# A change to a kernel

A Trainium2 kernel in Tile for eight cores. Each change is traced through the code before it is run; then its result is given, and at the end why.

## The inputs

From the reference program:

~~~python
kernel_name = 'mk_xattn_ffn_d2_seqx_r8_2553f0'
~~~

The reference program's inputs, by name, type and shape, before any split over the cores:

~~~text
x: bfloat16 [16, 64, 256]
ctx_512: bfloat16 [16, 64, 64]
L0_ffn_router_w: bfloat16 [8, 256]
L0_ffn_gate_w: bfloat16 [8, 512, 256]
L0_ffn_up_w: bfloat16 [8, 512, 256]
L0_ffn_down_w: bfloat16 [8, 256, 512]
L1_xattn_Wq: bfloat16 [2048, 256]
L1_xattn_w_kc_q: bfloat16 [16, 128, 192]
L1_xattn_w_kc_kv: bfloat16 [16, 128, 64]
L1_xattn_W_qr: bfloat16 [16, 192, 64]
L1_xattn_W_kr: bfloat16 [16, 64, 64]
L1_xattn_Wo: bfloat16 [256, 2048]
L1_ffn_weight: bfloat16 [256, 256]
L1_ffn_scale: bfloat16 [256]
L1_ffn_expert_masks: bfloat16 [32, 256, 256]
L1_ffn_router_w: bfloat16 [32, 256]
~~~

## The kernel

This version passes the check below. Parts that the changes do not touch are left out, as marked.

~~~python
import numpy as np
from concourse import mybir
F = mybir.dt.float32
B = mybir.dt.bfloat16
H = mybir.dt.float16
ALU = mybir.AluOpType
ACT = mybir.ActivationFunctionType
AX = mybir.AxisListType
EPS = 1e-5
RND = 1536.0
I16 = mybir.dt.int16
C8 = ("core_a", "core_b", "hbm")
GROUPS = [list(range(8))]
def input_shard_spec():
    return {
        "x": (C8, None, None),
        "ctx_512": (C8, None, None),
        "L0_ffn_gate_w": (C8, None, None),
        "L0_ffn_up_w": (C8, None, None),
        "L0_ffn_down_w": (C8, None, None),
        "L1_xattn_Wq": (C8, None),
        "L1_xattn_w_kc_q": (C8, None, None),
        "L1_xattn_w_kc_kv": (C8, None, None),
        "L1_xattn_W_qr": (C8, None, None),
        "L1_xattn_W_kr": (C8, None, None),
        "L1_xattn_Wo": (None, C8),
        "L1_ffn_expert_masks": (C8, None, None),
    }
def _tables():
    ident = np.eye(128, dtype=np.float16)
    sel = np.zeros((128, 2, 2, 2, 64), np.float16)
    for kk in range(4):
        for half in range(2):
            for g in range(4):
                sel[32 * kk + kk * 8 + half * 4 + g, half, g // 2, g % 2, :] = 1
    s32 = np.arange(64, dtype=np.float32)
    def rope(dim):
        inv = (1.0 / 10000.0 ** (np.arange(0, dim, 2, dtype=np.float32) / dim)).astype(np.float32)
        f = s32[:, None] * inv[None, :]
        return np.repeat(np.sin(f), 2, axis=-1), np.repeat(np.cos(f), 2, axis=-1)
    sq, cq = rope(192)
    sk, ck = rope(64)
    c2 = np.zeros((128, 128), np.float16)
    c2[0:64, 0:64] = ck
    c2[64:128, 0:64] = ck
    sk2 = sk.copy()
    sk2[:, :32] *= -1
    c2[0:64, 64:128] = sk2
    c2[64:128, 64:128] = sk2
    rq = np.zeros((96, 2, 2, 2, 2, 64), np.float16)
    rq[:, 0, :, 0] = cq[:, :96].T[:, None, None, :]
    rq[:, 0, :, 1] = cq[:, 96:].T[:, None, None, :]
    rq[:, 1, :, 0] = sq[:, 96:].T[:, None, None, :]
    rq[:, 1, :, 1] = -sq[:, :96].T[:, None, None, :]
    cen = np.full((128, 2, 257), -1.0 / 256.0, np.float16)
    for c in range(2):
        cen[np.arange(128), c, c * 128 + np.arange(128)] += 1
    cen[:, :, 256] = 1.0 / 256.0
    return ident, sel.reshape(128, 512), c2, rq.reshape(96, 1024), cen.reshape(128, 514)
def kernel(tc, ins, outs):
    nc = tc.nc
    with nc.allow_low_precision(reason="fp16/bf16 operands"):
        with tc.sbuf_pool(name="sb", bufs=1) as p, tc.sbuf_pool(name="wk", bufs=3) as wk, \
                tc.psum_pool(name="pa", bufs=4) as pa, tc.psum_pool(name="pb", bufs=3) as pb, \
                tc.psum_pool(name="ph", bufs=1) as ph:
            ET = mybir.EngineType
            with tc.manual_schedule(engines={ET.PE, ET.DVE, ET.Activation, ET.Pool, ET.SP}):
                _emit(tc, ins, outs, p, wk, pa, pb, ph)
SCHEDULE = """
wpos/V/- rwp/PE/A trp/PE/A xcp/PE/A rwpx/S/- pos/V/- wneg/V/- wop1/PE/A xcpx/S/- neg/V/- trpx/V/- wop0/PE/B
ap1/PE/B trq/PE/B lgp/PE/A wop0x/S/- kvp/PE/A dp0/PE/B ap0/PE/A trqx/S/- gate0/PE/B lgpx/V/- up0/PE/A wop1x/S/-
mx8/V/- gate1/PE/A ap1x/S/- up1/PE/B nv1/V/- ga/V/- e8/S/- dT0/V/- rl0/S/- cw/V/- ap0x/V/- r20/S/- gate2/PE/B
rcs/V/- rl1/S/- ua/V/- comb/V/- diag0/G/- r21/S/- act0/V/- vp/PE/A up2/PE/B mm0/V/- rl2/S/- act1/V/- gate3/PE/A
vpx/S/- r22/S/- rl3/S/- vv0/V/- mp/PE/A mm1/V/- up3/PE/B ys0/G/- gate4/PE/A r23/S/- rv0/V/- act2/V/- vv1/V/-
rl4/S/- mpx/S/- tm0/G/- up4/PE/B mm2/V/- dp3/PE/A r24/S/- act3/V/- gate5/PE/B rl5/S/- rv1/V/- diag2/G/- tm1/G/-
vv2/V/- T0/PE/A mm3/V/- dT3/S/- rv2/V/- qt0/V/- up5/PE/A ys1/G/- vv3/V/- dp1/PE/B dp2/PE/B gate6/PE/A T1/PE/A
tm2/G/- act4/V/- r25/S/- dT2/S/- wsend/G/- rv3/V/- dT1/S/- up6/PE/B act5/V/- mm4/V/- gate7/PE/B ys2/G/- mm5/V/-
rl6/S/- r26/S/- qt1/V/- D0/PE/B tm3/G/- vv4/V/- vv5/V/- rl7/S/- T2/PE/A diag3/G/- act6/V/- y0/S/- D1/PE/A rv4/V/-
qt2/V/- mm6/V/- T3/PE/A ys3/G/- qt3/V/- rv5/V/- vv6/V/- kvT/S/- tm4/G/- up7/PE/B r27/S/- D2/PE/B act7/V/- T4/PE/A
rv6/V/- D3/PE/B y1/S/- tm5/G/- qt4/V/- mm7/V/- r1p/PE/A T5/PE/A ys4/G/- vv7/V/- tm6/G/- qt5/V/- D4/PE/A y4/S/-
T6/PE/B D5/PE/A rv7/V/- tm7/V/- T7/PE/A qt6/V/- qt7/V/- diag1/G/- ys6/G/- D6/PE/A y3/S/- y2/S/- y6/S/- D7/PE/B
K00/PE/B K21/PE/B K41/PE/A ys5/G/- wtp/PE/A ys7/G/- y5/V/- KM00/V/- K61/PE/A K01/PE/B KM41/V/- mk1/PE/A y7/S/-
KM01/S/- K40/PE/B wts/V/- KM61/S/- wm1/V/- mk0/PE/A x2send/G/- K60/PE/B heat_a/PE/- x2p/PE/A heat_b/PE/- KM60/V/-
KM40/S/- wm0/V/- mk3/PE/A h2t/V/- hp/PE/B heat_c/PE/- sq2/S/- K20/PE/B rw1T/S/- hT/V/- wm3/V/- Q5/PE/A Q4/PE/A
Q2/PE/B qb5/S/- Q6/PE/A KM21/V/- KM20/S/- qb4/V/- qc5/V/- qc4/V/- Q7/PE/B qs4/V/- Q3/PE/A rs2/G/- qb2/S/- qs5/G/-
qb6/S/- qc2/V/- S4/PE/B qs6/G/- we0/G/- qb7/S/- qs2/V/- Q1/PE/A qc6/V/- S5/PE/- qb3/S/- qc7/V/- qb1/S/- Q0/PE/B
mean2/V/- S6/PE/A qs7/V/- nx2/V/- S2/PE/B qc3/V/- qs3/G/- qc1/V/- qb0/S/- nx3/V/- NX2/PE/- qc0/V/- qs0/V/-
S3/PE/- NX3/PE/- nx1/V/- exp2/S/- S7/PE/A sm2/V/- nx4/V/- S0/PE/A rsm2/V/- qs1/G/- En2/G/- exp3/S/- sm3/V/-
S1/PE/- nx0/V/- rsm3/V/- NX1/PE/- En3/G/- NX4/PE/- exp1/S/- exp4/S/- sm1/V/- NX0/PE/- rsm1/V/- sm4/V/- exp0/S/-
wfs0/G/- ep2/PE/B ep3/PE/B En1/G/- ET2/S/- ET3/S/- cp3/PE/A sm0/V/- cp2/PE/B rsm4/V/- rsm0/V/- En0/V/- ep1/PE/A
mk2/PE/A ep0/PE/B we1/G/- cT3/S/- En4/V/- ET1/V/- ET0/V/- ao3/PE/- cT2/S/- ep4/PE/B cp1/PE/A ET4/V/- cp0/PE/B
cp4/PE/A xc2/V/- xc2u/G/- ao2/PE/- cT1/S/- wm2/V/- ao1/PE/- cT0/S/- ao0/PE/- cT4/S/- ao4/PE/- wfs1/G/-
"""
class _Ops:
    def __init__(self):
        self.ops = {}
    def add(self, name, eng, fn, deps=(), reads=(), alloc=(), rel=0.0, boost=0.0):
        assert name not in self.ops
        self.ops[name] = fn
    def issue(self, engines, bank):
        for item in SCHEDULE.split():
            name, e, b = item.split("/")
            bank[0] = b
            self.ops.pop(name)(engines[e])
        assert not self.ops
def _emit(tc, ins, outs, p, wk, pa, pb, ph):
    nc = tc.nc
    V, S, G, T = nc.vector, nc.scalar, nc.gpsimd, nc.tensor
    out = outs[0]
    id_np, sel_np, c2_np, rq_np, cen_np = _tables()
    id_d = nc.inline_tensor(id_np, name="tab_id")
    sel_d = nc.inline_tensor(sel_np, name="tab_sel")
    c2_d = nc.inline_tensor(c2_np, name="tab_k")
    cen_d = nc.inline_tensor(cen_np, name="tab_cen")
    rq_d = nc.inline_tensor(rq_np, name="tab_q")
    cnt = [0]
    def sb(shape, dt, name):
        cnt[0] += 1
        return p.tile(shape, dt, name=name, tag=f"{name}_{cnt[0]}")
    def w(shape, dt, name, tag=None):
        return wk.tile(shape, dt, name=name, tag=tag or name)
    def psA(shape, dt, name):
        return pa.tile(shape, dt, name=name, tag="A")
    def psB(shape, dt, name):
        return pb.tile(shape, dt, name=name, tag="B")
    def exchange(dst, stream):
        return tc.collective(replica_groups=GROUPS, shared_outs=[dst], sems=1, stream=stream)
    def send(cc, dst, src, kw=dict(repeat="R p f -> S p R f")):
        cc.remote_dma_broadcast_einops(dst, src, remote_sem=cc.sems[0], **kw)
        cc.wait_inc(cc.sems[0], 16, acquire=[dst])
    D = nc.sync.dma_start
    x = sb([128, 256], B, "x")
    D(out=x[:], in_=ins["x"][:].rearrange("b s d -> (b s) d"))
    ctx = sb([128, 2, 64], B, "ctx")
    cin = ins["ctx_512"][:].rearrange("b s d -> s b d")
    S.dma_start(out=ctx[0:64], in_=cin)
    identt = sb([128, 128], H, "ident")
    D(out=identt[:], in_=id_d[:])
    ident = identt[:]
    S.dma_start(out=ctx[64:128], in_=cin)
    wraw = {}
    for nm in ("gate", "up"):
        t = sb([128, 4, 256], B, nm + "_raw")
        D(out=t[:], in_=ins[f"L0_ffn_{nm}_w"][0].rearrange("(c p) d -> p c d", p=128))
        wraw[nm] = t
    sel = sb([128, 512], H, "sel")
    D(out=sel[:], in_=sel_d[:])
    wqr = sb([96, 2, 2, 64], B, "wqr")
    for half in range(2):
        D(out=wqr[:, half], in_=ins["L1_xattn_W_qr"][:, half * 96:(half + 1) * 96, :].rearrange("h q r -> q h r"))
    t = sb([128, 2, 512], B, "down_raw")
    D(out=t[:], in_=ins["L0_ffn_down_w"][0].rearrange("(c p) d -> p c d", p=128))
    wraw["down"] = t
    wkr = sb([64, 2, 64], B, "wkr")
    D(out=wkr[:], in_=ins["L1_xattn_W_kr"][:].rearrange("h d r -> d h r"))
    wq = sb([128, 2, 256], B, "wq")
    D(out=wq[:], in_=ins["L1_xattn_Wq"][:].rearrange("(h k) d -> k h d", k=128))
    kcq = sb([128, 2, 192], B, "kcq")
    D(out=kcq[:], in_=ins["L1_xattn_w_kc_q"][:].rearrange("h k q -> k h q"))
    kckv = sb([128, 2, 64], B, "kckv")
    D(out=kckv[:], in_=ins["L1_xattn_w_kc_kv"][:].rearrange("h k d -> k h d"))
    wo = sb([128, 2, 256], B, "wo")
# ... lines 163 to 181 left out
    hot = ph.tile([128, 512], F, name="hot", tag="hot")
    def heat(n, t=hot):
        for _ in range(n):
            T.matmul(t[:], lhsT=hz[:, 0:128], rhs=hz[:], start=True, stop=True)
# ... lines 186 to 189 left out
    V.memset(ones[:], 1.0)
    nm = sb([128, 32], H, "nm")
    V.memset(nm[:], 0.0)
    ctxz = sb([64, 2, 2, 4, 4, 4, 8], H, "ctxz")
    V.memset(ctxz[:], 0.0)
    VB = sb([128, 2, 8, 2, 9], H, "VB")
# ... lines 196 to 202 left out
    NW = 1218
    wsend = sb([128, NW], H, "wsend")
    wall_ = sb([128, 8, NW], H, "wall_")
    cc1 = exchange(rcv[:], "x1")
# ... lines 207 to 217 left out
    KB = sb([128, 2, 2, 4, 64], H, "KB")
# ... lines 219 to 252 left out
    def abs_sum(i, nmw):
        junk = w([128, 1024], B, "junk", "act")
        S.activation(junk[:], wraw[nmw][:].rearrange("p a c -> p (a c)"), ACT.Abs, accum_out=cols[:, i:i + 1])
# ... lines 256 to 270 left out
    def mean_abs(c0, c1_):
        totp = psB([128, 3], F, "totp")
        T.matmul(totp[:, c0:c1_], lhsT=ones[:], rhs=cols[:, c0:c1_], start=True, stop=True)
        return totp
    def thresholds(totp, c0, c1_):
        V.tensor_scalar(bw[:, c0:c1_], totp[:, c0:c1_], 1.0 / 131072.0, EPS, ALU.mult, ALU.max)
        V.tensor_scalar(th[:, c0:c1_], bw[:, c0:c1_], 0.5, None, ALU.mult)
        V.tensor_scalar(nth[:, c0:c1_], bw[:, c0:c1_], -0.5, None, ALU.mult)
    for pr in range(2):
        for kk in (2 * pr, 2 * pr + 1):
            V.tensor_reduce(nm[:, kk * 8:kk * 8 + 8], Sb[kk][:].rearrange("p h g t -> p (h g) t"), axis=AX.X, op=ALU.max, negate=True)
        nm4 = sb([128, 4, 32], H, "nm4")
        V.tensor_copy(nm4[:], nm[:].unsqueeze(1).to_broadcast([128, 4, 32]))
        if pr == 1:
            totp = mean_abs(0, 3)
# ... lines 286 to 303 left out
    def compare(i, nmw):
        raw = wraw[nmw][:].rearrange("p a c -> p (a c)")
        pos = w([128, 1024], B, "pos", "rl")
        neg = w([128, 1024], B, "neg", "r2")
        V.tensor_scalar(pos[:], raw, th[:, i:i + 1], None, ALU.is_gt)
        V.tensor_scalar(neg[:], raw, nth[:, i:i + 1], None, ALU.is_lt)
        tern[nmw] = (pos, neg)
    wT = {}
    def transpose_weight(nmw):
        wt = sb([128, 1024], B, nmw + "T")
        pos, neg = tern[nmw]
        for j in range(2):
            wp = psB([128, 512], F, "wp")
            for c in range(4):
                o = c * 256 + j * 128
                T.matmul(wp[:, c * 128:(c + 1) * 128], lhsT=pos[:, o:o + 128], rhs=identb[:], start=True, stop=False)
                T.matmul(wp[:, c * 128:(c + 1) * 128], lhsT=neg[:, o:o + 128], rhs=nident[:], start=False, stop=True)
            S.copy(wt[:, j * 512:(j + 1) * 512], wp[:])
        wT[nmw] = wt
    def transpose_down():
        wt = sb([128, 4, 258], H, "downT")
        pos, neg = tern["down"]
        for ic in range(4):
            wp = psB([128, 257], F, "wp")
            for hc in range(2):
                o = hc * 512 + ic * 128
                T.matmul(wp[:], lhsT=pos[:, o:o + 128], rhs=cen[:, hc], start=hc == 0, stop=False)
                T.matmul(wp[:], lhsT=neg[:, o:o + 128], rhs=ncen[:, hc], start=False, stop=hc == 1)
            S.copy(wt[:, ic, 0:257], wp[:])
        wT["down"] = wt
# ... lines 334 to 355 left out
    def centre(a, b_, name):
        xs = sb([128, 256], F, name)
        sm_ = sb([128, 1], F, name + "sm")
        V.tensor_tensor_reduce(out=xs[:], in0=a, in1=b_, scale=1.0, scalar=0.0, op0=ALU.add, op1=ALU.add, accum_out=sm_[:])
        nmn = sb([128, 1], F, name + "nm")
        V.tensor_scalar(nmn[:], sm_[:], -1.0 / 256.0, None, ALU.mult)
        return xs, nmn
    def rstd(xc_, name, up=1.0):
        ssq = sb([128, 1], F, name + "sq")
        jk = w([128, 256], F, "sqj", "qb")
        S.activation(jk[:], xc_, ACT.Square, accum_out=ssq[:])
        ve = sb([128, 1], F, name + "ve")
        rs = sb([128, 1], F, name + "rs")
        def finish():
            G.tensor_scalar(ve[:], ssq[:], 1.0 / 256.0, EPS / (up * up), ALU.mult, ALU.add)
            G.tensor_tensor(rs[:], ve[:], nhalf[:], ALU.pow)
        return rs, finish
# ... lines 373 to 381 left out
    UP = 64.0
# ... lines 383 to 401 left out
    G.memset(y[:, :, 257:258], 0.0)
    G.memset(wsend[:, 1217:1218], 0.0)
    rcf = rcv[:, :, 256:258].bitcast(F).rearrange("p r o -> p (r o)")
    ga = sb([128, 8], F, "ga")
    ua = sb([128, 8], F, "ua")
    wqrT = sb([128, 192], B, "wqrT")
    wkrT = sb([128, 64], B, "wkrT")
# ... lines 409 to 411 left out
    lg = sb([128, 8], F, "lg")
    mx8 = sb([128, 8], F, "mx8")
    nv1 = sb([128, 1], F, "nv1")
    e8 = sb([128, 8], F, "e8")
    cw = sb([128, 8], F, "cw")
    cs = sb([128, 1], F, "cs")
    rcs = sb([128, 1], F, "rcs")
    comb = sb([128, 8], F, "comb")
    diag = sb([128, 8, 128], H, "diag")
    def Aall(c, r, lo, n):
        return wall_[:, r, c * 384 + lo:c * 384 + lo + n]
    P = _Ops()
    cls = [None]
    f = {}
    X1_AT = 3.1
    def op(name, eng, deps=(), reads=(), alloc=(), rel=0.0, boost=0.0):
        def reg(fn):
            P.add(name, eng, fn, deps, reads, alloc, rel, boost)
            return fn
        return reg
    def copy(e, o_, i_):
        (S.copy if e is S else V.tensor_copy)(o_, i_)
    def psP(shape, dt, name):
        return (psA if cls[0] == "A" else psB)(shape, dt, name)
    def pair(name, pe, ev, mk, out_, view=lambda t: t, deps=()):
        def go(e):
            f[name] = mk()
        P.add(name, {"PE": pe}, go, deps=deps, alloc=["P"])
        P.add(name + "x", ev, lambda e: copy(e, out_, view(f[name])), reads=[name])
    def mk_trp():
        t = psP([128, 2, 96], B, "trp")
        for half in range(2):
            T.transpose(t[:, half], wqr[:, half].rearrange("q h r -> q (h r)"), identb[0:96, 0:96])
        return t
    def mk_trp2():
        t = psP([128, 64], B, "trp2")
        T.transpose(t[:], wkr[:].rearrange("d h r -> d (h r)"), identb[0:64, 0:64])
        return t
    def mk_xcp():
        t = psP([128, 2, 128], F, "xcp")
        for half in range(2):
            T.transpose(t[:, half], xc[:, half * 128:(half + 1) * 128], identf[:])
        return t
    def mk_rwp():
        t = psP([128, 2, 8], B, "rwp")
        for half in range(2):
            T.transpose(t[:, half], rw0[:, half * 128:(half + 1) * 128], identb[0:8, 0:8])
        return t
    pair("trp", .12, {"V": .17, "S": .2}, mk_trp, wqrT[:], lambda t: t[:].rearrange("p a c -> p (a c)"))
    pair("trq", .04, {"V": .1, "S": .13}, mk_trp2, wkrT[:], lambda t: t[:])
    pair("xcp", .3, {"V": .33, "S": .26}, mk_xcp, xcT[:], lambda t: t[:])
    pair("rwp", .1, {"V": .08, "S": .13}, mk_rwp, rw0T[:], lambda t: t[:])
    for h in range(2):
        def mk_wop(h=h):
            t = psP([128, 257], F, "wop")
            for c in range(2):
                T.matmul(t[:], lhsT=wo[:, c, h * 128:(h + 1) * 128], rhs=cen[:, c], start=c == 0, stop=c == 1)
            return t
        pair(f"wop{h}", .26, {"S": .27, "V": .33}, mk_wop, woT[:, h, 0:257], lambda t: t[:])
    def mk_lgp():
        t = psP([128, 8], F, "lgp")
        for half in range(2):
            T.matmul(t[:], lhsT=xcT[:, half], rhs=rw0T[:, half], start=half == 0, stop=half == 1)
        return t
    pair("lgp", .3, {"V": .07, "S": .13}, mk_lgp, lg[:], lambda t: t[:], deps=["xcpx", "rwpx"])
    for c in range(2):
        def mk_ap(c=c):
            t = psP([128, 384], F, "ap")
            for h in range(2):
                T.matmul(t[:, h * 192:(h + 1) * 192], lhsT=wq[:, h, c * 128:(c + 1) * 128], rhs=kcq[:, h], start=True, stop=True)
            return t
        pair(f"ap{c}", .2, {"S": .37, "V": .46}, mk_ap, wsend[:, c * 384:(c + 1) * 384], lambda t: t[:])
    def mk_mp():
        t = psP([128, 192], F, "mp")
        for h in range(2):
            T.matmul(t[64 * h:64 * h + 64], lhsT=wkrT[64 * h:64 * h + 64], rhs=wqrT[64 * h:64 * h + 64], start=True, stop=True, tile_position=(64 * h, 64 * h))
        return t
    pair("mp", .1, {"V": .27, "S": .21}, mk_mp, wsend[:, 768:960], lambda t: t[:], deps=["trpx", "trqx"])
    def mk_vp():
        t = psP([128, 257], F, "vp")
        for h in range(2):
            T.matmul(t[64 * h:64 * h + 64], lhsT=kckv[:, h], rhs=woT[:, h, 0:257], start=True, stop=True, tile_position=(0, 64 * h))
        return t
    pair("vp", .22, {"V": .33, "S": .27}, mk_vp, wsend[:, 960:1217], lambda t: t[:], deps=["wop0x", "wop1x"])
    @op("ga", {"V": .13}, rel=X1_AT)
    def _(e):
        V.tensor_scalar(ga[:], rcf, bw[:, 0:1], None, ALU.mult)
    @op("ua", {"V": .13}, rel=X1_AT)
    def _(e):
        V.tensor_scalar(ua[:], rcf, bu127[:], None, ALU.mult)
    @op("mx8", {"V": .08}, deps=["lgpx"])
    def _(e):
        V.max(mx8[:], lg[:])
    @op("nv1", {"V": .07}, deps=["mx8"])
    def _(e):
        V.scalar_tensor_tensor(nv1[:], mx8[:, 0:1], -1.0, rs1[:], ALU.mult, ALU.mult)
    def combine_diag(q):
        G.tensor_tensor(diag[:, 2 * q:2 * q + 2], ident.unsqueeze(1).to_broadcast([128, 2, 128]),
                        comb[:, 2 * q:2 * q + 2].unsqueeze(2).to_broadcast([128, 2, 128]), ALU.mult)
    def ffn_ops(r):
        def first(nm):
            def go(e):
                t = f[nm, r] = psP([128, 512], F, nm)
                for half in range(2):
                    T.matmul(t[:], lhsT=rcv[:, r, half * 128:(half + 1) * 128].bitcast(B), rhs=wT[nm][:, half * 512:(half + 1) * 512], start=half == 0, stop=half == 1)
            return go
        P.add(f"gate{r}", {"PE": .53}, first("gate"), rel=X1_AT, deps=[f"up{r - 1}"] if r else [], alloc=["P"])
        P.add(f"up{r}", {"PE": .53}, first("up"), deps=[f"gate{r}"], alloc=["P"])
        @op(f"rl{r}", {"S": .57}, deps=["ga"], reads=[f"gate{r}"], alloc=["rl"])
        def _(e):
            f["rl", r] = w([128, 512], F, "rl")
            S.activation(f["rl", r][:], f["gate", r][:], ACT.Relu, scale=ga[:, r:r + 1])
        @op(f"r2{r}", {"S": .52}, reads=[f"rl{r}"], alloc=["r2"])
        def _(e):
            f["r2", r] = w([128, 512], F, "r2")
            S.activation(f["r2", r][:], f["rl", r][:], ACT.Square)
        @op(f"act{r}", {"V": .66}, deps=["ua"], reads=[f"up{r}", f"r2{r}"], alloc=["act"])
        def _(e):
            f["act", r] = w([128, 512], F, "act")
            V.scalar_tensor_tensor(f["act", r][:], f["up", r][:], ua[:, r:r + 1], f["r2", r][:], ALU.mult, ALU.mult)
        @op(f"mm{r}", {"V": .6}, reads=[f"act{r}"], alloc=["mm"])
        def _(e):
            f["mm", r] = w([128, 1], F, "mm")
            V.tensor_reduce(f["mm", r][:], f["act", r][:], axis=AX.X, op=ALU.max, apply_absolute_value=True)
        @op(f"vv{r}", {"V": .07}, reads=[f"mm{r}"], alloc=["vv"])
        def _(e):
            f["vv", r] = w([128, 1], F, "vv")
            V.tensor_scalar(f["vv", r][:], f["mm", r][:], 1.0 / 127.0, EPS, ALU.mult, ALU.max)
        @op(f"rv{r}", {"V": .07}, reads=[f"vv{r}"], alloc=["rv"])
        def _(e):
            f["rv", r] = w([128, 1], F, "rv")
            V.reciprocal(f["rv", r][:], f["vv", r][:])
        @op(f"tm{r}", {"V": .4, "G": .66}, reads=[f"act{r}", f"rv{r}"], alloc=["tm"])
        def _(e):
            f["tm", r] = w([128, 512], H, "tm")
            e.tensor_scalar(f["tm", r][:], f["act", r][:], f["rv", r][:], RND, ALU.mult, ALU.add)
        @op(f"ys{r}", {"G": .14}, reads=[f"vv{r}"], alloc=["ys"])
        def _(e):
            f["ys", r] = w([128, 1], F, "ys")
            G.tensor_tensor(f["ys", r][:], f["vv", r][:], bd127[:], ALU.mult)
        @op(f"T{r}", {"PE": .26}, deps=[f"D{r - 2}"] if r >= 2 else [], reads=[f"tm{r}"], alloc=["P"])
        def _(e):
            f["qtp", r] = psP([128, 512], H, "qtp")
            for ic in range(4):
                T.transpose(f["qtp", r][:, ic * 128:(ic + 1) * 128], f["tm", r][:, ic * 128:(ic + 1) * 128], ident)
        @op(f"qt{r}", {"V": .33}, reads=[f"T{r}"], alloc=["qt"])
        def _(e):
            f["qt", r] = w([128, 512], B, "qt")
            V.tensor_scalar(f["qt", r][:], f["qtp", r][:], RND, 127.0, ALU.subtract, ALU.min)
        @op(f"D{r}", {"PE": .53}, deps=[f"dT{i}" for i in range(4)], reads=[f"qt{r}"], alloc=["P"])
        def _(e):
            f["yp", r] = psP([128, 257], F, "yp")
            for ic in range(4):
                T.matmul(f["yp", r][:], lhsT=f["qt", r][:, ic * 128:(ic + 1) * 128], rhs=wT["down"][:, ic, 0:257], start=ic == 0, stop=ic == 3)
        @op(f"y{r}", {"S": .36, "V": .36}, reads=[f"D{r}", f"ys{r}"], boost=(7 - r) * 2.0)
        def _(e):
            if e is S:
                S.activation(y[:, r, 0:257], f["yp", r][:], ACT.Copy, scale=f["ys", r][:])
            else:
                V.tensor_scalar(y[:, r, 0:257], f["yp", r][:], f["ys", r][:], None, ALU.mult)
    @op("wsend", {"G": .3}, deps=["ap0x", "ap1x", "mpx", "vpx"], rel=2.5)
    def _(e):
        send(cc, wall_[:], wsend[:])
        ccw.__exit__(None, None, None)
        f["cc2"] = exchange(yr[:], "x2")
        f["c2"] = f["cc2"].__enter__()
    dt_ = sb([128, 4, 258], H, "downT")
    wT["down"] = dt_
    for nm, tag, o_ in (("pos", "rl", ALU.is_gt), ("neg", "r2", ALU.is_lt)):
        def go(e, nm=nm, tag=tag, o_=o_):
            f[nm] = w([128, 1024], B, nm, tag)
            V.tensor_scalar(f[nm][:], wraw["down"][:].rearrange("p a c -> p (a c)"), (th if nm == "pos" else nth)[:, 2:3], None, o_)
        P.add(nm, {"V": .4}, go, alloc=[tag])
    for ic in range(4):
        def go(e, ic=ic):
            f["dp", ic] = wp = psP([128, 257], F, "wp")
            for hc in range(2):
                o = hc * 512 + ic * 128
                T.matmul(wp[:], lhsT=f["pos"][:, o:o + 128], rhs=cen[:, hc], start=hc == 0, stop=False)
                T.matmul(wp[:], lhsT=f["neg"][:, o:o + 128], rhs=ncen[:, hc], start=False, stop=hc == 1)
        P.add(f"dp{ic}", {"PE": .53}, go, reads=["pos", "neg"], alloc=["P"])
        def go(e, ic=ic):
            copy(e, dt_[:, ic, 0:257], f["dp", ic][:])
        P.add(f"dT{ic}", {"S": .27, "V": .33}, go, reads=[f"dp{ic}"])
    @op("e8", {"S": .29}, deps=["nv1"])
    def _(e):
        S.activation(e8[:], lg[:], ACT.Exp, bias=nv1[:], scale=rs1[:])
    @op("cw", {"V": .14}, deps=["e8"])
    def _(e):
        V.scalar_tensor_tensor(cw[:], lg[:], mx8[:, 1:2], e8[:], ALU.is_ge, ALU.mult, accum_out=cs[:])
    @op("rcs", {"V": .07}, deps=["cw"])
    def _(e):
        V.reciprocal(rcs[:], cs[:])
    @op("comb", {"V": .13}, deps=["rcs"])
    def _(e):
        V.tensor_scalar(comb[:], cw[:], rcs[:], None, ALU.mult)
    for q in range(4):
        P.add(f"diag{q}", {"G": .57}, lambda e, q=q: combine_diag(q), deps=["comb"])
    kvT = sb([128, 128], H, "kvT")
    KM = sb([96, 2, 8, 2, 128], H, "KM")
    @op("kvp", {"PE": .17}, alloc=["P"])
    def _(e):
        f["kvp"] = kvp = psP([128, 128], F, "kvp")
        for b in range(2):
            for d in range(2):
                T.matmul(kvp[64 * d:64 * d + 64, 64 * b:64 * b + 64], lhsT=kvr[64 * d:64 * d + 64, b], rhs=ident[64 * d:64 * d + 64, 64 * d:64 * d + 64], start=True, stop=True, tile_position=(64 * d, 64 * d))
    @op("kvT", {"S": .16}, reads=["kvp"])
    def _(e):
        S.copy(kvT[:], f["kvp"][:])
    for r in range(0, 8, 2):
        for h in range(2):
            def go(e, r=r, h=h):
                f["kmp", r, h] = t = psP([96, 2, 2, 128], F, "kmp")
                for rr in range(2):
                    for half in range(2):
                        T.matmul(t[:, rr, half], lhsT=wall_[64 * h:64 * h + 64, r + rr, 768 + half * 96:768 + (half + 1) * 96], rhs=kvT[64 * h:64 * h + 64], start=True, stop=True, tile_position=(64 * h, 0))
            P.add(f"K{r}{h}", {"PE": .27}, go, deps=["kvT", ("wsend", 6.9)], alloc=["P"])
            def go(e, r=r, h=h):
                copy(e, KM[:, h, r:r + 2], f["kmp", r, h][:])
            P.add(f"KM{r}{h}", {"S": .48, "V": .6}, go, reads=[f"K{r}{h}"])
    wpos = sb([128, 512], B, "wpos")
    wneg = sb([128, 512], B, "wneg")
    fwf = fw[:].rearrange("p c i -> p (c i)")
    P.add("wpos", {"V": .2}, lambda e: V.tensor_scalar(wpos[:], fwf, 0.25, None, ALU.is_gt))
    P.add("wneg", {"V": .2}, lambda e: V.tensor_scalar(wneg[:], fwf, -0.25, None, ALU.is_lt))
    wts = sb([128, 2, 256], B, "wts")
    Wall = [sb([128, 8, 1024], B, f"Wall{e}") for e in range(2)]
    wms = [sb([128, 1024], B, f"wm{e}") for e in range(2)]
    @op("wtp", {"PE": .53}, deps=["wpos", "wneg"], alloc=["P"])
    def _(e):
        f["wtp"] = wtp = psP([128, 2, 256], F, "wtp")
        for ic in range(2):
            for oc in range(2):
                o = oc * 256 + ic * 128
                T.matmul(wtp[:, ic, oc * 128:(oc + 1) * 128], lhsT=wpos[:, o:o + 128], rhs=identb[:], start=True, stop=False)
                T.matmul(wtp[:, ic, oc * 128:(oc + 1) * 128], lhsT=wneg[:, o:o + 128], rhs=nident[:], start=False, stop=True)
    @op("wts", {"V": .6}, reads=["wtp"])
    def _(e):
        V.tensor_tensor(wts[:], f["wtp"][:], fsc[:].unsqueeze(1).to_broadcast([128, 2, 256]), ALU.mult)
    for m in range(4):
        def go(e, m=m):
            f["mk", m] = t = psP([128, 2, 256], B, "mkp")
            for ic in range(2):
                for oc in range(2):
                    T.transpose(t[:, ic, oc * 128:(oc + 1) * 128], msk[:, m, oc, ic * 128:(ic + 1) * 128], identb[:])
        P.add(f"mk{m}", {"PE": .27}, go, deps=["wtp"], alloc=["P"])
        def go(e, m=m):
            V.tensor_tensor(wms[m // 2][:, (m % 2) * 512:(m % 2 + 1) * 512], f["mk", m][:].rearrange("p a c -> p (a c)"), wts[:].rearrange("p a c -> p (a c)"), ALU.mult)
        P.add(f"wm{m}", {"V": .34}, go, deps=["wts"], reads=[f"mk{m}"])
    for r in range(8):
        ffn_ops(r)
    @op("x2send", {"G": .1}, deps=[f"y{r}" for r in range(8)] + [f"diag{q}" for q in range(4)])
    def _(e):
        send(f["c2"], yr[:], y[:], dict(rearrange="R p S f -> S p R f"))
        f["cc2"].__exit__(None, None, None)
    for i in range(2):
        def go(e, i=i):
            f["wf", i] = exchange(Wall[i][:], f"wf{i}")
            f["wfc", i] = f["wf", i].__enter__()
        P.add(f"we{i}", {"G": .05}, go, deps=["x2send" if i == 0 else "wfs0"], rel=33.0 * i)
        def go(e, i=i):
            send(f["wfc", i], Wall[i][:], wms[i][:])
            f["wf", i].__exit__(None, None, None)
        P.add(f"wfs{i}", {"G": .3}, go, deps=[(f"we{i}", 2.4), f"wm{2 * i}", f"wm{2 * i + 1}"], rel=39.0 * i, boost=6.0 - 4 * i)
    h2t = sb([128, 256], H, "h2t")
    hT = sb([128, 2, 128], H, "hT")
    xc2 = sb([128, 256], F, "xc2")
    mean2 = sb([128, 1], F, "mean2")
    xc2u = sb([128, 256], F, "xc2u")
    GR = [(0, 1), (2, 3), (4, 5), (6,), (7,)]
    @op("x2p", {"PE": 1.0}, deps=[("x2send", 2.25)], alloc=["P"])
    def _(e):
        f["x2p"] = psP([128, 257], F, "x2p")
        for i in range(8):
            T.matmul(f["x2p"][:], lhsT=diag[:, i], rhs=yr[:, i, 0:257], start=i == 0, stop=i == 7)
    @op("h2t", {"V": .34}, reads=["x2p"])
    def _(e):
        V.scalar_tensor_tensor(h2t[:], f["x2p"][:, 0:256], 1.0 / UP, xcs[:], ALU.mult, ALU.add)
    @op("sq2", {"S": .4}, deps=["h2t"], alloc=["qb"])
    def _(e):
        f["rs2"], f["fin2"] = rstd(h2t[:], "l2", UP)
    @op("rs2", {"G": .7}, reads=["sq2"], boost=3.0)
    def _(e):
        f["fin2"]()
    @op("hp", {"PE": .13}, deps=["h2t"], alloc=["P"])
    def _(e):
        f["hp"] = psP([128, 2, 128], H, "hp")
        for half in range(2):
            T.transpose(f["hp"][:, half], h2t[:, half * 128:(half + 1) * 128], ident)
    @op("hT", {"V": .2}, reads=["hp"])
    def _(e):
        V.tensor_copy(hT[:], f["hp"][:])
    @op("xc2", {"V": .34}, reads=["x2p"], boost=6.0)
    def _(e):
        V.scalar_tensor_tensor(xc2[:], f["x2p"][:, 0:256], 1.0 / UP, xcs[:], ALU.mult, ALU.add)
    @op("mean2", {"V": .07}, reads=["x2p"], boost=6.0)
    def _(e):
        V.tensor_tensor(mean2[:], f["x2p"][:, 256:257], nmean[:], ALU.subtract)
    @op("xc2u", {"G": .36}, deps=["xc2"])
    def _(e):
        G.tensor_scalar(xc2u[:], xc2[:], UP, 0.0, ALU.mult, ALU.add)
    aop = hot[:, 0:257]
    n_ao = [0]
    n_q = [0, 0]
    for nm_, n_h in (('a', 4), ('b', 1), ('c', 1)):
        P.add('heat_' + nm_, {}, lambda e, n_h=n_h: heat(n_h))
    def query_ops(r):
        @op(f"Q{r}", {"PE": .53}, deps=["hT"], alloc=["P"])
        def _(e):
            f["Q", r] = t = psP([96, 2, 2, 128], F, "qbp")
            for h in range(2):
                for half in range(2):
                    for c in range(2):
                        T.matmul(t[:, h, half], lhsT=Aall(c, r, h * 192 + half * 96, 96), rhs=hT[:, c], start=c == 0, stop=c == 1)
        @op(f"qb{r}", {"S": .48, "V": .6}, reads=[f"Q{r}"], alloc=["qb"])
        def _(e):
            f["qb", r] = w([96, 512], H, "qb")
            copy(e, f["qb", r][:], f["Q", r][:].rearrange("p h a t -> p (h a t)"))
        for i, nm in enumerate(("qc", "qs")):
            def go(e, i=i, nm=nm):
                f[nm, r] = t = p.tile([96, 2, 2, 128], H, name=nm, tag=f"{nm}{n_q[i] % 4}")
                n_q[i] += 1
                e.tensor_tensor(t[:].rearrange("p h a t -> p (h a t)"), f["qb", r][:], rot_t[:, i], ALU.mult)
            P.add(f"{nm}{r}", {"V": .34, "G": 1.11} if nm == "qs" else {"V": .34}, go, reads=[f"qb{r}"], alloc=[nm])
    def group_ops(g):
        rs = GR[g]
        n = len(rs)
        two = n == 2
        s0 = f"S{rs[0]}"
        all_s = [f"S{r}" for r in rs]
        for j, r in enumerate(rs):
            def go(e, j=j, r=r):
                if j == 0:
                    f["sc", g] = psP([128, n, 2, 64], F, "sc")
                sc, qc, qs = f["sc", g], f["qc", r], f["qs", r]
                for h in range(2):
                    for b in range(2):
                        terms = [(qc, 0, 0), (qc, 1, 1), (qs, 1, 0), (qs, 0, 1)]
                        for i, (qq, a, kh) in enumerate(terms):
                            T.matmul(sc[64 * b:64 * b + 64, j, h], lhsT=qq[:, h, a, 64 * b:64 * b + 64], rhs=KM[:, h, r, kh, 64 * b:64 * b + 64],
                                     start=j == 0 and h == 0 and i == 0, stop=i == 3, tile_position=(0, 64 * b), skip_group_check=True)
            P.add(f"S{r}", {"PE": .33}, go, deps=[f"KM{r // 2 * 2}{h}" for h in range(2)],
                  reads=[f"qc{r}", f"qs{r}"] + ([s0] if j else []), alloc=[] if j else ["P"])
        @op(f"nx{g}", {"V": .34 if two else .2}, reads=all_s, alloc=["nx"])
        def _(e):
            f["nx", g] = w([128, 2 * n], F, "nx")
            V.tensor_reduce(f["nx", g][:], f["sc", g][:].rearrange("p j h l -> p (j h) l"), axis=AX.X, op=ALU.max, negate=True)
        @op(f"NX{g}", {"PE": .4 if two else .25}, reads=[f"nx{g}", s0])
        def _(e):
            T.matmul(f["sc", g][:].rearrange("p j h l -> p (j h) l"), lhsT=identf[:], rhs=f["nx", g][:].unsqueeze(2).to_broadcast([128, 2 * n, 64]),
                     start=False, stop=True, skip_group_check=True)
        @op(f"exp{g}", {"S": .36 if two else .25}, deps=["rs2"], reads=[f"NX{g}", s0], alloc=["E"])
        def _(e):
            f["E", g] = w([128, 2 * n, 64], H, "E")
            S.activation(f["E", g][:], f["sc", g][:].rearrange("p j h l -> p (j h) l"), ACT.Exp, scale=f["rs2"][:])
        @op(f"sm{g}", {"V": .34 if two else .2}, reads=[f"exp{g}"], alloc=["sm"])
        def _(e):
            f["sm", g] = w([128, 2 * n], F, "sm")
            V.tensor_reduce(f["sm", g][:], f["E", g][:], axis=AX.X, op=ALU.add)
        @op(f"rsm{g}", {"V": .09}, reads=[f"sm{g}"], alloc=["rsm"])
        def _(e):
            f["rsm", g] = w([128, 2 * n], F, "rsm")
            V.reciprocal(f["rsm", g][:], f["sm", g][:])
        @op(f"En{g}", {"V": .34 if two else .2, "G": .57 if two else .35}, reads=[f"exp{g}", f"rsm{g}"], alloc=["En"])
        def _(e):
            f["En", g] = w([128, 2 * n, 64], H, "En")
            e.tensor_tensor(f["En", g][:], f["E", g][:], f["rsm", g][:].unsqueeze(2).to_broadcast([128, 2 * n, 64]), ALU.mult)
        @op(f"ep{g}", {"PE": .13 if two else .07}, reads=[f"En{g}"], alloc=["P"])
        def _(e):
            f["ep", g] = psP([128, n, 128], H, "ep")
            for j in range(n):
                T.transpose(f["ep", g][:, j], f["En", g][:, 2 * j:2 * j + 2].rearrange("p h l -> p (h l)"), ident)
        @op(f"ET{g}", {"S": .26 if two else .16, "V": .25 if two else .15}, reads=[f"ep{g}"], alloc=["ET"])
        def _(e):
            f["ET", g] = w([128, n, 128], H, "ET")
            copy(e, f["ET", g][:], f["ep", g][:])
        @op(f"cp{g}", {"PE": .2 if two else .13}, reads=[f"ET{g}"], alloc=["P"])
        def _(e):
            f["cp", g] = cp = psP([128, n, 2, 64], F, "cp")
            for j in range(n):
                for b in range(2):
                    for h in range(2):
                        T.matmul(cp[64 * h:64 * h + 64, j, b], lhsT=kvr[64 * h:64 * h + 64, b], rhs=f["ET", g][64 * h:64 * h + 64, j, 64 * b:64 * b + 64], start=True, stop=True, tile_position=(64 * h, 64 * h))
        @op(f"cT{g}", {"S": .26 if two else .16, "V": .34 if two else .2}, reads=[f"cp{g}"], alloc=["cT"])
        def _(e):
            f["cT", g] = w([128, n, 128], H, "cT")
            copy(e, f["cT", g][:], f["cp", g][:].rearrange("p j b s -> p j (b s)"))
        @op(f"ao{g}", {"PE": .13 * n}, reads=[f"cT{g}"], boost=(len(GR) - g) * 2.0)
        def _(e):
            for j, r in enumerate(rs):
                T.matmul(aop, lhsT=f["cT", g][:, j], rhs=wall_[:, r, 960:1217], start=n_ao[0] == 0, stop=n_ao[0] == 7)
                n_ao[0] += 1
    for r in range(8):
        query_ops(r)
    for g in range(len(GR)):
        group_ops(g)
    rw1T = sb([128, 2, 32], B, "rw1T")
    @op("r1p", {"PE": .14}, alloc=["P"])
    def _(e):
        f["r1p"] = psP([128, 2, 32], B, "r1p")
        for half in range(2):
            T.transpose(f["r1p"][:, half], rw1[:, half * 128:(half + 1) * 128], identb[0:32, 0:32])
    @op("rw1T", {"S": .1}, reads=["r1p"])
    def _(e):
        S.copy(rw1T[:], f["r1p"][:])
    P.issue(dict(PE=T, V=V, S=S, G=G), cls)
    aop = hot[:, 0:257]
    OC = [(0, 128), (128, 64), (192, 64)]
    yp3 = [psA([128, 512], F, "y3") for _ in range(2)]
    hx = yp3[0]
    heat(2, hx)
    h3 = sb([128, 256], H, "h3")
    V.scalar_tensor_tensor(h3[:], aop[:, 0:256], 1.0 / UP, xc2[:], ALU.mult, ALU.add)
    rs3, rs3_fin = rstd(h3[:], "l3", UP)
    rs3_fin()
# ... lines 827 to 833 left out
    for half in range(2):
        T.matmul(l3p[:], lhsT=h3T[:, half], rhs=rw1T[:, half], start=half == 0, stop=half == 1)
    heat(2, hx)
    mx3 = sb([128, 1], F, "mx3")
# ... lines 838 to 840 left out
    amean = sb([128, 1], F, "amean")
    V.tensor_tensor(amean[:], aop[:, 256:257], mean2[:], ALU.add)
    nmx3 = sb([128, 1], F, "nmx3")
    V.scalar_tensor_tensor(nmx3[:], mx3[:], -1.0, rs3[:], ALU.mult, ALU.mult)
    xms = {}
    CH = [(0, 0, 2), (0, 2, 2), (0, 4, 4)] + [(e, r0, 4) for e in range(1, 4) for r0 in (0, 4)]
    NC_ = len(CH)
    def pick(g):
        e, r0, n = CH[g]
        ohp = (psA if g % 3 == 2 else psB)([128, n, 128], F, "ohp")
        for j in range(n):
            eg = (r0 + j) * 4 + e
            T.matmul(ohp[:, j], lhsT=oh[:, eg:eg + 1].to_broadcast([128, 128]), rhs=ident, start=True, stop=True)
        ohb = w([128, n, 128], H, "ohb", "tm")
        S.copy(ohb[:], ohp[:])
        xm = w([128, 2, n, 128], H, "xm", ("rl", "r2", "act")[g % 3])
        V.tensor_tensor(xm[:], h3T[:].unsqueeze(2).to_broadcast([128, 2, n, 128]), ohb[:].unsqueeze(1).to_broadcast([128, 2, n, 128]), ALU.mult)
        xms[g] = xm
    def apply(g, oc):
        e, r0, n = CH[g]
        for j in range(n):
            for half in range(2):
                o = (e % 2) * 512 + half * 256 + OC[oc][0]
                T.matmul(yp3[oc][:, 0:OC[oc][1]], lhsT=xms[g][:, half, j], rhs=Wall[e // 2][:, r0 + j, o:o + OC[oc][1]],
                         start=(g == 0 and j == 0 and half == 0), stop=(g == NC_ - 1 and j == n - 1 and half == 1))
    fall = sb([128, 8, 256], B, "fall")
    fin = [sb([128, n], B, f"fin{c0}") for c0, n in OC]
    AH = 4
# ... lines 869 to 875 left out
    def route_weight():
        S.activation(e3[:], l3p[:], ACT.Exp, bias=nmx3[:], scale=rs3[:], accum_out=s3[:])
        V.reciprocal(rs3s[:], s3[:])
        V.tensor_tensor(tw[:], rs3s[:], rs3[:], ALU.mult)
        V.scalar_tensor_tensor(x3[:], aop[:, 0:256], amean[:], xc2u[:], ALU.add, ALU.add)
    late = sb([128, 1], F, "late")
    outr = out[:].rearrange("(r b) s d -> (b s) r d", r=8)
    def store(eng, oc):
        c0, n = OC[oc]
        eng.dma_start(out=outr[:, :, c0:c0 + n], in_=fall[:, :, c0:c0 + n])
    for oc in range(len(OC)):
# ... lines 887 to 889 left out
        if oc == 2:
            yp3.append(psA([128, 512], F, "y3"))
        for g in range(NC_):
            apply(g, oc)
# ... lines 894 to 907 left out
~~~

## The check

Each version is built for the chip and then run in the instruction-level simulator with its race detector on. The run must end, and the outputs must be finite and agree with the reference within bounds. A version can fail by a data race, a semaphore race, a deadlock, NaN or inf, wrong values, a read of memory that it has not written, or a refusal by the build. The simulator fills memory that was never written with NaN and refuses most reads of bytes that still belong to an earlier tile. Tile gives a tile its slot at its first write; tiles of one tag take their slots in the order in which the code first writes them, while other ready work may be reordered; a deadlock over slots is found when the kernel is built.

## Change 1, to the kernel above

~~~diff
--- before.py
+++ after.py
@@ -67,29 +67,30 @@
             with tc.manual_schedule(engines={ET.PE, ET.DVE, ET.Activation, ET.Pool, ET.SP}):
                 _emit(tc, ins, outs, p, wk, pa, pb, ph)
 SCHEDULE = """
-wpos/V/- rwp/PE/A trp/PE/A xcp/PE/A rwpx/S/- pos/V/- wneg/V/- wop1/PE/A xcpx/S/- neg/V/- trpx/V/- wop0/PE/B
-ap1/PE/B trq/PE/B lgp/PE/A wop0x/S/- kvp/PE/A dp0/PE/B ap0/PE/A trqx/S/- gate0/PE/B lgpx/V/- up0/PE/A wop1x/S/-
-mx8/V/- gate1/PE/A ap1x/S/- up1/PE/B nv1/V/- ga/V/- e8/S/- dT0/V/- rl0/S/- cw/V/- ap0x/V/- r20/S/- gate2/PE/B
-rcs/V/- rl1/S/- ua/V/- comb/V/- diag0/G/- r21/S/- act0/V/- vp/PE/A up2/PE/B mm0/V/- rl2/S/- act1/V/- gate3/PE/A
-vpx/S/- r22/S/- rl3/S/- vv0/V/- mp/PE/A mm1/V/- up3/PE/B ys0/G/- gate4/PE/A r23/S/- rv0/V/- act2/V/- vv1/V/-
-rl4/S/- mpx/S/- tm0/G/- up4/PE/B mm2/V/- dp3/PE/A r24/S/- act3/V/- gate5/PE/B rl5/S/- rv1/V/- diag2/G/- tm1/G/-
-vv2/V/- T0/PE/A mm3/V/- dT3/S/- rv2/V/- qt0/V/- up5/PE/A ys1/G/- vv3/V/- dp1/PE/B dp2/PE/B gate6/PE/A T1/PE/A
-tm2/G/- act4/V/- r25/S/- dT2/S/- wsend/G/- rv3/V/- dT1/S/- up6/PE/B act5/V/- mm4/V/- gate7/PE/B ys2/G/- mm5/V/-
-rl6/S/- r26/S/- qt1/V/- D0/PE/B tm3/G/- vv4/V/- vv5/V/- rl7/S/- T2/PE/A diag3/G/- act6/V/- y0/S/- D1/PE/A rv4/V/-
-qt2/V/- mm6/V/- T3/PE/A ys3/G/- qt3/V/- rv5/V/- vv6/V/- kvT/S/- tm4/G/- up7/PE/B r27/S/- D2/PE/B act7/V/- T4/PE/A
-rv6/V/- D3/PE/B y1/S/- tm5/G/- qt4/V/- mm7/V/- r1p/PE/A T5/PE/A ys4/G/- vv7/V/- tm6/G/- qt5/V/- D4/PE/A y4/S/-
-T6/PE/B D5/PE/A rv7/V/- tm7/V/- T7/PE/A qt6/V/- qt7/V/- diag1/G/- ys6/G/- D6/PE/A y3/S/- y2/S/- y6/S/- D7/PE/B
-K00/PE/B K21/PE/B K41/PE/A ys5/G/- wtp/PE/A ys7/G/- y5/V/- KM00/V/- K61/PE/A K01/PE/B KM41/V/- mk1/PE/A y7/S/-
-KM01/S/- K40/PE/B wts/V/- KM61/S/- wm1/V/- mk0/PE/A x2send/G/- K60/PE/B heat_a/PE/- x2p/PE/A heat_b/PE/- KM60/V/-
-KM40/S/- wm0/V/- mk3/PE/A h2t/V/- hp/PE/B heat_c/PE/- sq2/S/- K20/PE/B rw1T/S/- hT/V/- wm3/V/- Q5/PE/A Q4/PE/A
-Q2/PE/B qb5/S/- Q6/PE/A KM21/V/- KM20/S/- qb4/V/- qc5/V/- qc4/V/- Q7/PE/B qs4/V/- Q3/PE/A rs2/G/- qb2/S/- qs5/G/-
-qb6/S/- qc2/V/- S4/PE/B qs6/G/- we0/G/- qb7/S/- qs2/V/- Q1/PE/A qc6/V/- S5/PE/- qb3/S/- qc7/V/- qb1/S/- Q0/PE/B
-mean2/V/- S6/PE/A qs7/V/- nx2/V/- S2/PE/B qc3/V/- qs3/G/- qc1/V/- qb0/S/- nx3/V/- NX2/PE/- qc0/V/- qs0/V/-
-S3/PE/- NX3/PE/- nx1/V/- exp2/S/- S7/PE/A sm2/V/- nx4/V/- S0/PE/A rsm2/V/- qs1/G/- En2/G/- exp3/S/- sm3/V/-
-S1/PE/- nx0/V/- rsm3/V/- NX1/PE/- En3/G/- NX4/PE/- exp1/S/- exp4/S/- sm1/V/- NX0/PE/- rsm1/V/- sm4/V/- exp0/S/-
-wfs0/G/- ep2/PE/B ep3/PE/B En1/G/- ET2/S/- ET3/S/- cp3/PE/A sm0/V/- cp2/PE/B rsm4/V/- rsm0/V/- En0/V/- ep1/PE/A
-mk2/PE/A ep0/PE/B we1/G/- cT3/S/- En4/V/- ET1/V/- ET0/V/- ao3/PE/- cT2/S/- ep4/PE/B cp1/PE/A ET4/V/- cp0/PE/B
-cp4/PE/A xc2/V/- xc2u/G/- ao2/PE/- cT1/S/- wm2/V/- ao1/PE/- cT0/S/- ao0/PE/- cT4/S/- ao4/PE/- wfs1/G/-
+neg/V/- rwp/PE/A ap1/PE/A xcp/PE/A wneg/V/- ap0/PE/A rwpx/V/- pos/V/- trp/PE/B xcpx/S/- ap0x/S/- ap1x/V/-
+wop1/PE/B wop0/PE/B lgp/PE/A dp2/PE/A wop1x/S/- lgpx/S/- wop0x/S/- wpos/V/- mx8/V/- nv1/V/- dp3/PE/A gate0/PE/B
+ga/V/- e8/S/- trpx/S/- up0/PE/A trq/PE/A gate1/PE/B ua/V/- cw/V/- rcs/V/- dT2/V/- trqx/V/- up1/PE/B rl0/S/-
+comb/V/- gate2/PE/A vp/PE/B r20/S/- kvp/PE/A rl1/S/- dT3/V/- up2/PE/A r21/S/- rl2/S/- gate3/PE/B vpx/S/- act0/V/-
+diag3/G/- r22/S/- up3/PE/A diag1/G/- mm0/V/- rl3/S/- act1/V/- r23/S/- vv0/V/- mp/PE/A gate4/PE/B up4/PE/B mm1/V/-
+rv0/V/- rl4/S/- diag0/G/- ys0/G/- act2/V/- diag2/G/- gate5/PE/B vv1/V/- tm0/G/- mm2/V/- T0/PE/A rv1/V/- mpx/S/-
+act3/V/- vv2/V/- tm1/G/- qt0/V/- up5/PE/B r24/S/- rv2/V/- gate6/PE/A dp1/PE/A dp0/PE/A rl5/S/- mm3/V/- wsend/G/-
+r25/S/- kvT/S/- T1/PE/B tm2/G/- ys2/G/- rl6/S/- act4/V/- vv3/V/- act5/V/- dT0/S/- up6/PE/A r26/S/- r1p/PE/B
+ys1/G/- rv3/V/- mm4/V/- gate7/PE/A tm3/G/- mm5/V/- vv4/V/- dT1/S/- D0/PE/A qt1/V/- T2/PE/B act6/V/- rv4/V/-
+tm4/G/- vv5/V/- D1/PE/A qt2/V/- rl7/S/- T3/PE/A up7/PE/B y0/S/- ys4/G/- r27/S/- rv5/V/- D2/PE/A mm6/V/- tm5/G/-
+T4/PE/A rw1T/S/- qt3/V/- y1/S/- ys3/G/- vv6/V/- D3/PE/B K40/PE/B act7/V/- rv6/V/- qt4/V/- tm6/G/- T5/PE/A mm7/V/-
+D4/PE/A y3/S/- vv7/V/- T6/PE/B ys7/G/- qt5/V/- y4/S/- ys5/G/- D5/PE/A rv7/V/- tm7/V/- T7/PE/B y2/S/- qt6/V/-
+D6/PE/A qt7/V/- D7/PE/A wtp/PE/A KM40/V/- y5/S/- ys6/G/- y7/V/- K60/PE/B mk2/PE/A y6/S/- mk1/PE/B KM60/S/-
+wts/V/- K20/PE/B x2send/G/- wm1/V/- KM20/S/- K21/PE/A K01/PE/A mk0/PE/A K41/PE/B mk3/PE/B heat_a/PE/- x2p/PE/B
+heat_b/PE/- wm2/V/- KM01/V/- wm0/V/- K61/PE/A wm3/V/- h2t/V/- xc2/V/- K00/PE/A KM21/S/- hp/PE/A heat_c/PE/-
+sq2/S/- mean2/V/- hT/V/- we0/G/- wfs0/G/- Q6/PE/A KM00/V/- KM61/S/- KM41/S/- qb6/S/- Q4/PE/B qs6/V/- qb4/S/-
+Q2/PE/B qc6/V/- Q3/PE/A qc4/V/- rs2/G/- Q7/PE/A qs4/V/- qb2/S/- Q5/PE/B qb3/S/- qb7/S/- S6/PE/A Q1/PE/A qs2/V/-
+qc2/V/- qs3/G/- qc3/V/- S2/PE/B Q0/PE/B qb5/S/- we1/G/- qs7/V/- qs5/G/- S3/PE/- qc7/V/- qb1/S/- S7/PE/A qb0/S/-
+qc5/V/- nx3/V/- NX3/PE/- nx1/V/- S4/PE/A qs0/V/- NX1/PE/- qc0/V/- qc1/V/- nx4/V/- S5/PE/- exp3/S/- sm3/V/-
+nx2/V/- qs1/G/- rsm3/V/- wfs1/G/- S0/PE/B S1/PE/- exp1/S/- sm1/V/- En3/G/- NX4/PE/- nx0/V/- NX2/PE/- exp4/S/-
+rsm1/V/- sm4/V/- exp2/S/- En1/V/- rsm4/V/- NX0/PE/- sm2/V/- ep3/PE/A En4/G/- ep1/PE/B rsm2/V/- exp0/S/- sm0/V/-
+ep4/PE/A ET3/S/- ET1/S/- cp1/PE/B cp3/PE/A En2/G/- rsm0/V/- ET4/S/- ep2/PE/A cp4/PE/B cT1/S/- En0/V/- ET2/V/-
+ep0/PE/A ET0/V/- cT3/S/- xc2u/G/- ao1/PE/- ao3/PE/- cp2/PE/B cp0/PE/A cT4/S/- ao4/PE/- cT2/S/- ao2/PE/- cT0/S/-
+ao0/PE/-
 """
 class _Ops:
     def __init__(self):
@@ -668,18 +669,18 @@
         def go(e, i=i):
             f["wf", i] = exchange(Wall[i][:], f"wf{i}")
             f["wfc", i] = f["wf", i].__enter__()
-        P.add(f"we{i}", {"G": .05}, go, deps=["x2send" if i == 0 else "wfs0"], rel=33.0 * i)
+        P.add(f"we{i}", {"G": .05}, go, deps=["x2send" if i == 0 else ("wfs0", 4.3)])
         def go(e, i=i):
             send(f["wfc", i], Wall[i][:], wms[i][:])
             f["wf", i].__exit__(None, None, None)
-        P.add(f"wfs{i}", {"G": .3}, go, deps=[(f"we{i}", 2.4), f"wm{2 * i}", f"wm{2 * i + 1}"], rel=39.0 * i, boost=6.0 - 4 * i)
+        P.add(f"wfs{i}", {"G": .3}, go, deps=[(f"we{i}", 2.4), f"wm{2 * i}", f"wm{2 * i + 1}"], boost=6.0 - 4 * i)
     h2t = sb([128, 256], H, "h2t")
     hT = sb([128, 2, 128], H, "hT")
     xc2 = sb([128, 256], F, "xc2")
     mean2 = sb([128, 1], F, "mean2")
     xc2u = sb([128, 256], F, "xc2u")
     GR = [(0, 1), (2, 3), (4, 5), (6,), (7,)]
-    @op("x2p", {"PE": 1.0}, deps=[("x2send", 2.25)], alloc=["P"])
+    @op("x2p", {"PE": 1.25}, deps=[("x2send", 2.25)], alloc=["P"])
     def _(e):
         f["x2p"] = psP([128, 257], F, "x2p")
         for i in range(8):
@@ -693,7 +694,7 @@
     @op("rs2", {"G": .7}, reads=["sq2"], boost=3.0)
     def _(e):
         f["fin2"]()
-    @op("hp", {"PE": .13}, deps=["h2t"], alloc=["P"])
+    @op("hp", {"PE": .38}, deps=["h2t"], alloc=["P"])
     def _(e):
         f["hp"] = psP([128, 2, 128], H, "hp")
         for half in range(2):
@@ -712,7 +713,6 @@
         G.tensor_scalar(xc2u[:], xc2[:], UP, 0.0, ALU.mult, ALU.add)
     aop = hot[:, 0:257]
     n_ao = [0]
-    n_q = [0, 0]
     for nm_, n_h in (('a', 4), ('b', 1), ('c', 1)):
         P.add('heat_' + nm_, {}, lambda e, n_h=n_h: heat(n_h))
     def query_ops(r):
@@ -729,8 +729,7 @@
             copy(e, f["qb", r][:], f["Q", r][:].rearrange("p h a t -> p (h a t)"))
         for i, nm in enumerate(("qc", "qs")):
             def go(e, i=i, nm=nm):
-                f[nm, r] = t = p.tile([96, 2, 2, 128], H, name=nm, tag=f"{nm}{n_q[i] % 4}")
-                n_q[i] += 1
+                f[nm, r] = t = wk.tile([96, 2, 2, 128], H, name=nm, tag=nm, bufs=4)
                 e.tensor_tensor(t[:].rearrange("p h a t -> p (h a t)"), f["qb", r][:], rot_t[:, i], ALU.mult)
             P.add(f"{nm}{r}", {"V": .34, "G": 1.11} if nm == "qs" else {"V": .34}, go, reads=[f"qb{r}"], alloc=[nm])
     def group_ops(g):
~~~

### Trace

1. Hunks. (a) SCHEDULE is replaced: new order on PE, DVE, Activation and Pool, new A/B letters for PSUM tiles (4 A slots, 3 B slots), and some operations moved between V, S and G. (b) `we1` and `wfs1` lose `rel` and get another delay. (c) `x2p` and `hp` change cost numbers. (d) `n_q` goes. (e) `qc`/`qs` tiles leave pool `p` (tags `qc0`..`qc3`, `qs0`..`qs3`, one slot each) for `wk.tile(..., tag=nm, bufs=4)`.

2. Hunks b and c. `add` stores only `self.ops[name] = fn`; `deps`, `rel`, `boost` and the costs are dropped. These edits emit nothing different.

3. Is every operation listed exactly once? `self.ops.pop(name)` raises on an unknown or repeated name, and `assert not self.ops` on a missing one. Each of gate, up, rl, r2, act, mm, vv, rv, tm, ys, T, qt, D, y, Q, qb, qc, qs, S counts 0 to 7; K and KM have 8 each, dp/dT/diag/mk/wm 4 each, the nine group operations 5 each (nx, NX, exp, sm, rsm, En, ep, ET, cp, and cT, ao as well), plus the singles. Complete.

4. Does any consumer precede its producer? Front: `neg`, `pos` precede `dp2`; `rwpx`, `xcpx` precede `lgp`; `wop1x`, `wop0x` precede `vp`; `trpx`, `trqx` precede `mp`; `ap0x ap1x vpx mpx` precede `wsend`, so no part of the tile `wsend` that they fill is sent unwritten. `dT2 dT3 dT0 dT1` all precede `D0`. `kvp`, `kvT` and `wsend` precede `K40`. All eight y and `diag3 diag1 diag0 diag2` precede `x2send`, which precedes `x2p`.

5. Back half: `wts` precedes all four wm; `wm1`, `wm0` precede `wfs0`, and `wm2`, `wm3` precede `wfs1`. KM60/KM61 precede `S6`, KM20/KM21 precede `S2`, KM40/KM41 precede `S4`, KM00/KM01 precede `S0`. `rs2` precedes the first exp. `xc2` precedes `xc2u`. None is inverted.

6. Do the score groups accumulate correctly? `start=j == 0 and h == 0 and i == 0` requires S0 before S1, S2 before S3, S4 before S5; all hold, and each NX follows both members and precedes its exp. Each `sc` has its own bank, and b=0/b=1 use partitions 0-63 and 64-127. The PSUM page of the Trainium skill says first_mm clears a whole bank on the written quadrants and later matmuls overwrite where bits are clear, so h=1 and j=1 start by overwriting. `ao1 ao3 ao4 ao2 ao0` totals 2+1+1+2+2 = 8, so start and stop land at `n_ao` 0 and 7; all heat blocks on `hot` come earlier.

7. PSUM tag A, can it lock? First trip: rwp, ap1, xcp, ap0 fill 4; their evacuations need nothing later. Then dp2, dp3, up0, trq fill 4; `dT2`, `trqx` on V release them. gate2, kvp join dp3, up0; up2 waits for `dT3`, whose V predecessors need only earlier PE work. Middle: kvp, up3, mp, T0 after act2 releases up2; then kvp, gate6, dp1, dp0. kvp lives until `kvT`, which does not need a later A tile. D1, D2, T3, T4 is again exactly 4, relieved by `qt3` and `y1`. D2, D3, T5, D4 is 4, relieved by `y3`, `qt5`. mk2, K21, K01, mk0 is 4, relieved on V and S. Last: ep4, cp3, ep2, ep0, cp0 drain through ET and cT. No release depends on the PE instruction waiting for it.

8. Tag B: trp, wop1, wop0; gate0 takes a wop slot after its evacuation. gate0, gate1, up1, then vp needs `rl0`. up1, vp, gate3 needs `rl1`. up4, gate5, up5; T1 needs `rl5`. K40, T6, T7 is 3. K41, mk3, x2p is 3, with `KM41` on S not behind anything needing a later B tile. Q5, sc of group 1, Q0 is 3; `qb5` and `qb0` drain. Closed.

9. SBUF ring `ys` (3 slots), now in order 0,2,1,4,3,7,5,6. ys4 waits for y0; ys3 for y1; ys7 for y3; ys5 for y4; ys6 for y2. Could G wait on S while S waits on G? y1 needs ys1, y3 needs ys3, y4 needs ys4; each is earlier on G than the waiter. S runs rl7, y0, r27, y1, y3, y4, y2, and r27 needs only act5 or earlier to free r2. No cycle.

10. `vv` ring: vv4 waits for ys1; vv6 for ys4, hence y0; vv7 for ys3, hence y1. D0 and D1 depend on qt0, qt1, well earlier on V. `act5` waits for tm2, `act6` for tm3 (rv3 earlier). `rl`/`r2`: pos and neg hold one slot each until dp1, dp0; the others turn over through r2r and actr, and dp1, dp0 do not need anything blocked by that. `tm` turns over by T, `qt` by D.

11. `qc`/`qs` with four slots. qs order 6,4,2,3,7,5,0,1: qs7 waits for S6, qs5 for S2, qs0 for S3 or S7, qs1 for S4 or S5; each S precedes the request. qc order 6,4,2,3,7,5,0,1 behaves the same: qc7 after S6, qc5 after S2, qc0 and qc1 after S3 and S7. `qb` (3 slots, `sqj` included): qb3 waits for qs6/qc6, qb7 for qs4/qc4, qb5 for qs2/qc2, qb1 for qs3/qc3, qb0 for qs7/qc7, all earlier on their engines. Bytes: 8 × 1024 per partition before and after, so no growth.

12. Tail rings: nx2 and nx0 reuse slots released by NX3 and NX1; E2 by sm3/En3, E0 by sm1/En1; rsm0 by En1; ET2 by cp3, ET0 by cp1; cT2 by ao1, cT0 by ao3. Each release is earlier in order.

13. Engine legality of moves: every PSUM read is on V or S (`lgpx`, `trpx`, `KM`, `ET2`); G keeps only SBUF operands (`En`, `tm`, `ys`, `xc2u`). The SBUF and PSUM pages forbid Pool only in PSUM.

14. Collectives: `wfs0` now stands before `rs2` on G, and `we1` before `qs1`. Entry order stays x2, wf0, wf1, each after the previous exit; Wall tiles are distinct, and each core runs the same order, so no core waits on one that awaits it in reverse. How entry works is not printed; ffn_ops as printed shows nothing contrary.

15. Forecast: a pass. The riskiest new access is the reuse of a `qs` slot by qs5 on G, closed by `S2` preceding it and releasing qs2. The remaining doubt is the per-tile `bufs=4` argument and unseen collective behaviour.

Verdict before the run: it passes the check (chance of passing: 88 in 100).

### Result

The version passed the check.

## Why change 1 passed

A near version deadlocked:

~~~text
concourse.bass_interp.DeadlockException: Deadlock detected!
Tile qc_1211 (needed by I-1212, InstTensorTensor from kernel.py::735) is waiting for a slot of tag 'qc1' of pool 'sb' (bufs=1); all of that tag's slots are held by qc_1073.
Tile qs_1170 (needed by I-1171, InstTensorTensor from kernel.py::735) is waiting for a slot of tag 'qs1' of pool 'sb' (bufs=1); all of that tag's slots are held by qs_1086.
If the tiles on a line above must be live at the same time, raise bufs= for their tag or give some of them another tag.
Core 0, ins I-1214, InstTensorReduce from kernel.py::759 deadlocked waiting for instruction I-1212, InstTensorTensor from kernel.py::735 to start in instruction I-1214
[cut]
~~~

From that version to this one:

~~~diff
--- before.py
+++ after.py
@@ -714,5 +714,4 @@
     aop = hot[:, 0:257]
     n_ao = [0]
-    n_q = [0, 0]
     for nm_, n_h in (('a', 4), ('b', 1), ('c', 1)):
         P.add('heat_' + nm_, {}, lambda e, n_h=n_h: heat(n_h))
@@ -731,6 +730,5 @@
         for i, nm in enumerate(("qc", "qs")):
             def go(e, i=i, nm=nm):
-                f[nm, r] = t = p.tile([96, 2, 2, 128], H, name=nm, tag=f"{nm}{n_q[i] % 4}")
-                n_q[i] += 1
+                f[nm, r] = t = wk.tile([96, 2, 2, 128], H, name=nm, tag=nm, bufs=4)
                 e.tensor_tensor(t[:].rearrange("p h a t -> p (h a t)"), f["qb", r][:], rot_t[:, i], ALU.mult)
             P.add(f"{nm}{r}", {"V": .34, "G": 1.11} if nm == "qs" else {"V": .34}, go, reads=[f"qb{r}"], alloc=[nm])
~~~

The change is most fragile at `qc5` and `qs5`. The new SCHEDULE writes qc tiles in the order 6, 4, 2, 3, 7, 5, 0, 1 (qs alike). On PE, `S6`, `S2`, `S3`, `S7` and `NX3` all come before `S4`; on V, `qc5` comes before `nx3`.

In the near version each tile had one of four one-slot tags, `tag=f"{nm}{n_q[i] % 4}"`. The sixth tile, `qc5`, therefore had to take tag `qc1` from the second, `qc4`, which only `S4` releases. `S4` is queued behind `NX3`, `NX3` reads `nx3`, and `nx3` is queued on V behind `qc5`: a cycle. The message fits: only the second and sixth qc tiles use tag 'qc1' (bufs=1), so its holder qc_1073 is `qc4` and I-1212 is `qc5`; TensorReduce I-1214, which waits for I-1212 to start, is `nx3`, the next operation on V. `qs5` on tag 'qs1' also waits for `S4`, but nothing that `S4` needs waits for `qs5`.

`wk.tile(..., tag=nm, bufs=4)` pools the four slots, so `qc5` and `qs5` can take the slot that `S2` frees. `S2` precedes `NX3` and needs neither of them. The rule is in the language description, that tiles of one tag share `bufs` slots, and the message shows its one-slot form.

The earlier kernel kept the rotation safe by order: qc ran 5, 4, 2, 6, 7, 3, 1, 0, and `S5`, `S4`, `S2`, `S6` all came before the first NX.

On a chip. No chip run of this version is shown, and a pass in the simulator leaves that open.

The trace in hindsight. The forecast was right. Step 11 decided it: "qc5 after S2" holds only with pooled slots. It did not walk the `nx3`, `NX3`, `S4` cycle that a one-slot tag makes.

False: step 11, "qs1 for S4 or S5": the eighth tile needs a fourth release, and the first four are `S6`, `S2`, `S3`, `S7`. Step 10, "vv4 waits for ys1": the second release is `ys2`, which G runs before `ys1`; `vv5` needs `ys1`. Step 12, "ET2 by cp3, ET0 by cp1": PE runs `cp1` first. Step 3, "nine group operations": eleven are listed. Step 7, "D2, D3, T5, D4 is 4, relieved by y3, qt5": the schedule has `D3/PE/B`, so `D3` holds a B slot and `y3` frees none of tag A. Step 1, `wfs1` gets "another delay": it only loses `rel`; the new delay is on `we1`. None alters the outcome.

The result settles the doubts about `bufs=4` and the collectives for the simulator. Step 14's account of entry rested on unprinted behaviour.

To carry over. When a schedule is reordered over tiles rotated through one-slot tags, check for each reuse that the reader freeing that exact slot is not queued behind something that waits on the new tile; four slots under one tag need only enough earlier releases, whichever tiles they free.
